# A change to a kernel

A Trainium2 kernel in raw Bass. Each change is traced through the code before it is run; then its result is given, and at the end why.

## The inputs

From the reference program:

~~~python
kernel_name = 'mk_adaln_ffn_d1_seqx_r2_eb3615'
_drawn_inputs = setup_inputs
def setup_inputs(seed: int=0):
    np.random.seed(seed)
    _w = jnp.asarray
    def _rec_inputs():
        import jax
        import jax.numpy as jnp
        _rk = jax.random.key(seed)
        x = -0.0003929 + 0.9999 * jax.random.normal(jax.random.fold_in(_rk, 1), (4, 1024, 512), jnp.float32)
        _lenS = 1024 - jax.random.randint(jax.random.fold_in(_rk, 7), (4,), 0, max(1, 1024 // 4) + 1, jnp.int32)
        _lenS2 = 1024 - jax.random.randint(jax.random.fold_in(_rk, 8), (4,), 0, max(1, 1024 // 4) + 1, jnp.int32)
        itok_B_0_63 = jax.random.randint(jax.random.fold_in(_rk, 11), (4,), 0, 64, jnp.int32)
        return (x, itok_B_0_63)
    x, itok_B_0_63 = _rec_inputs()
    def _L0_cond_setup():
        import jax, jax.numpy as jnp
        import numpy as np
        NUM_CATEGORIES = 64
        INPUT_DIM = 512
        HIDDEN_DIM = 512
        B = 128
        S = 64
        key = jax.random.key(seed)
        kx, kc, kw = jax.random.split(key, 3)
        x = jax.random.normal(kx, (B, S, INPUT_DIM), dtype=jnp.float32)
        cat_ids = jax.random.randint(kc, (B,), 0, NUM_CATEGORIES, dtype=jnp.int32)
        W = 0.02 * jax.random.normal(kw, (NUM_CATEGORIES, INPUT_DIM, HIDDEN_DIM), dtype=jnp.float32)
        b = jnp.zeros((NUM_CATEGORIES, HIDDEN_DIM), dtype=jnp.float32)
        return {'x': x, 'cat_ids': cat_ids, 'W': W, 'b': b}
    _L0_cond_all = _L0_cond_setup()
    _L0_cond_in = {k: v for k, v in _L0_cond_all.items() if k in ('W', 'b')}
    del _L0_cond_all
    def _L0_ffn_setup():
        import math
        import jax, jax.numpy as jnp
        import numpy as np
        B, S, D, F, E = (8, 1024, 512, 2048, 8)
        CAPACITY_FACTOR = 1.0
        key = jax.random.key(seed)
        k1, k2, k3, k4 = jax.random.split(key, 4)
        x = jax.random.normal(k1, (B, S, D), dtype=jnp.float32)
        Wr = jax.random.normal(k2, (D, E), dtype=jnp.float32) * (1.0 / math.sqrt(D))
        W1 = jax.random.normal(k3, (E, D, F), dtype=jnp.float32) * (1.0 / math.sqrt(D))
        W2 = jax.random.normal(k4, (E, F, D), dtype=jnp.float32) * (1.0 / math.sqrt(F))
        return {'x': x, 'Wr': Wr, 'W1': W1, 'W2': W2}
    _L0_ffn_all = _L0_ffn_setup()
    _L0_ffn_in = {k: v for k, v in _L0_ffn_all.items() if k in ('Wr', 'W1', 'W2')}
    del _L0_ffn_all
    return {'x': x, 'itok_B_0_63': itok_B_0_63, 'L0_cond_W': _L0_cond_in['W'], 'L0_cond_b': _L0_cond_in['b'], 'L0_ffn_Wr': _L0_ffn_in['Wr'], 'L0_ffn_W1': _L0_ffn_in['W1'], 'L0_ffn_W2': _L0_ffn_in['W2']}
def setup_inputs(seed=0):
    import zlib
    import numpy as np
    out = dict(_drawn_inputs(seed))
    spreads = {'L0_cond_b': (0.0, 0.1)}
    factors = {}
    for name, (base, spread) in spreads.items():
        noise = np.random.default_rng([zlib.crc32(name.encode()), seed]).standard_normal(out[name].shape)
        drawn = base * np.exp(spread * noise) if base else spread * noise
        out[name] = jnp.asarray(drawn.astype(out[name].dtype))
    for name, factor in factors.items():
        out[name] = (out[name] * factor).astype(out[name].dtype)
    return out
~~~

## The kernel

This version passes the check below. Parts that the changes do not touch are left out, as marked.

~~~python
import concourse.bass as bass
from concourse import mybir
from contextlib import ExitStack
def moe_kernel(nc, x, x_t, cat, cond_w, cond_wt, cond_b, w_r, w_1, w_2, out, h_rows):
    f32, f32r = mybir.dt.float32, mybir.dt.float32r
    bf16, f16, u32 = mybir.dt.bfloat16, mybir.dt.float16, mybir.dt.uint32
    ALU = mybir.AluOpType
    ACTF = mybir.ActivationFunctionType
    AX = mybir.AxisListType
    P = 128
    TOKENS, D = x.shape
    E = w_r.shape[1]
    F = w_1.shape[2]
    CATS = cond_w.shape[0]
    BATCH = cat.shape[1]
    CAP = TOKENS // E
    DK = D // P
    CH = 512
    TPC = CH // P
    NCH = TOKENS // CH
    NT = TOKENS // P
    CPB = NCH // BATCH
    SB = CAP // P
    FT = F // P
# ... lines 25 to 37 stand in the diff
    Q = 6
    SKIP = 2 * TOKENS
    ctx = ExitStack()
    with ctx:
        def sb(name, shape, dt):
            return ctx.enter_context(nc.sbuf_tensor(name, shape, dt))
        def sem(name):
            return ctx.enter_context(nc.semaphore(name))
        stage = sb("stage", [P, 4, DK, CH], f32)
        w1s = sb("w1_split", [P, 2, 2, DK, CH], f32r)
        w2s = sb("w2_split", [P, 2, 2, DK, CH], f32r)
        xts = sb("xt_split", [P, 4, 2, DK, CH], f32r)
# ... lines 50 to 84 stand in the diff
        tok_all = sb("tok_all", [P, E, SB], u32)
        put_all = sb("put_all", [P, E, SB], u32)
        p_low = sb("p_low", [P, E, SB], f32)
        p_all = sb("p_all", [P, E, SB], f32)
        p_cur = sb("p_cur", [P, SB], f32)
        y_ps = ctx.enter_context(nc.psum_tensor("y_ps", [P, SB, D], f32))
        acc_ps = ctx.enter_context(nc.psum_tensor("acc_ps", [P, 2, CH], f32))
# ... lines 92 to 101 stand in the diff
        s_brow = [sem(f"bias_rows{b}_loaded") for b in range(BATCH)]
        s_x0 = [sem(f"first_xt_block{k}") for k in range(DK)]
# ... lines 104 to 111 stand in the diff
        s_wlo = sem("cond_lo_done")
        s_lt = sem("logits_t_done")
        s_ltc = sem("logits_t_copied")
        s_lg = sem("logits_done")
        s_diff = sem("diff_done")
        s_exp = sem("exp_done")
        s_oh = sem("onehot_done")
        s_rank = sem("rank_done")
        s_sel = sem("select_done")
        s_tab = sem("table_step_done")
# ... lines 122 to 139 left out
        s_hg = [sem(f"h_gathered{n}") for n in range(SB)]
# ... lines 141 to 150 left out
        def _(sp):
            def load_w1(e, q, slot):
                sp.dma_start(stage[:, slot, :, :],
                             w1_v[:, bass.ds(e, 1), :, q * CH:(q + 1) * CH].rearrange("p o k f -> p (o k) f")
                             ).then_inc(s_stage[slot], 16)
            def load_w2(n, slot):
                sp.dma_start(stage[:, 2 + slot, :, :],
                             w2_v[:, bass.ds(n, 1), :, :].rearrange("p o k d -> p (o k) d")
                             ).then_inc(s_stage[2 + slot], 16)
            sp.dma_start(cat_sb[0:1, :], cat).then_inc(s_cat, 16)
            sp.wait_ge(s_cat, 16)
            cats = [sp.value_load(cat_sb[0:1, b:b + 1], min_val=0, max_val=CATS - 1) for b in range(BATCH)]
            def cond_view(b):
                return cond_w[bass.ds(cats[b], 1), :, :].rearrange("o (k p) h -> p (o k) h", p=P)
            for k in range(DK):
                sp.dma_start(stage[:, 1, k, :], cond_view(0)[:, k, :]).then_inc(s_w0[k], 16)
            def load_cond_wt(b):
                sp.dma_start(stage[:, 0, :, :], cond_wt[bass.ds(cats[b], 1), :, :].rearrange(
                    "o (p k) d -> p (o k) d", p=P)).then_inc(s_stage[0], 16)
            def load_xt(c):
                sp.dma_start(stage[:, 2 + c % 2, :, :], xt_v[:, :, c * CH:(c + 1) * CH]
                             ).then_inc(s_stage[2 + c % 2], 16)
            def copy_x(b):
                n = TOKENS // BATCH
                sp.dma_start(out[b * n:(b + 1) * n, :], x[b * n:(b + 1) * n, :]).then_inc(s_keep, 16)
            load_xt(1)
            def load_bias_rows(b):
                sp.dma_start(b_rows[:, b, :], cond_b[bass.ds(cats[b], 1), :].to_broadcast([P, D])
                             ).then_inc(s_brow[b], 16)
# ... lines 180 to 207 stand in the diff
                sp.wait_ge(s_accf, TPC * (NCH - 1) + t + 1)
                sp.dma_start(h_v[:, NCH - 1, t, :], rows[:, (NCH - 1) % 2, t, :]).then_inc(s_hlast, 16)
            def load_later(e, q):
                later = q + 2
                sp.wait_ge(s_w1lo, e * (2 * QN) + 2 * (q + 1))
                load_w1(e + later // QN, later % QN, q % 2)
                sp.wait_ge(s_w2lo, e * (2 * QN) + 2 * (q + 1))
                load_w2(e * QN + later, q % 2)
            for s in range(SB):
                sp.wait_ge(s_hg[s], 16)
            with sp.Fori(0, E - 1) as e:
                for q in range(QN):
                    load_later(e, q)
            for q in range(QN - 2):
                load_later(E - 1, q)
            sp.wait_ge(s_w1lo, 2 * (E * QN - 1))
            sp.sem_inc(s_stage[0], 16)
            sp.wait_ge(s_w2lo, 2 * (E * QN - 1))
            sp.sem_inc(s_stage[2], 16)
        @block.gpsimd
# ... lines 228 to 234 stand in the diff
            nc.gpsimd.memset(count[:, 0, :], 0.0).then_inc(s_mask, 1)
            pool.wait_ge(s_mask, 6)
            nc.gpsimd.affine_select(out=ident[:, :], in_=ident[:, :], compare_op=ALU.not_equal, fill=1.0,
                                    base=0, pattern=[[-1, P]], channel_multiplier=1).then_inc(s_mask, 1)
            nc.gpsimd.affine_select(out=before[:, :], in_=before[:, :], compare_op=ALU.is_gt, fill=0.0,
# ... lines 240 to 246 stand in the diff
            nc.gpsimd.iota(payload[:, :, 1], pattern=[[0, NT]], base=0, channel_multiplier=1,
                           allow_small_or_imprecise_dtypes=True).then_inc(s_mask, 1)
            for c in range(NCH - 1):
                pool.wait_ge(s_accf, TPC * (c + 1))
                pool.dma_start(h_v[:, c, :, :], rows[:, c % 2, :, :]).then_inc(s_hst[c % 2], 16)
            def gather(which, source, e, done):
                for s in range(SB):
# ... lines 254 to 258 left out
            pool.wait_ge(s_hst[0], 16 * (NCH // 2))
            pool.wait_ge(s_hst[1], 16 * (NCH // 2 - 1))
            pool.wait_ge(s_hlast, 16 * TPC)
            gather(0, h_rows, 0, s_hg)
            gather(1, x, 0, [s_xg] * SB)
            pool.wait_ge(s_tp, DK)
            gather(0, h_rows, 1, s_hg)
            pool.wait_ge(s_keep, 16 * BATCH)
            for e in range(E):
                for s in range(SB):
# ... lines 269 to 273 left out
                for s in range(SB):
                    pool.wait_ge(s_y, SB * e + s + 2)
                    pool.indirect_dma_start(
                        out=out, out_offset=bass.IndirectOffsetOnAxis(ap=put_all[:, e, s:s + 1], axis=0),
                        in_=rows[:, 1, s, :], in_offset=None,
                        bounds_check=TOKENS - 1, oob_is_err=False).then_inc(s_put, 16)
                pool.wait_ge(s_put, 16 * SB * (e + 1))
                if e + 1 < E:
# ... lines 282 to 297 stand in the diff
                else:
                    act.wait_ge(s_stage[1], 16 * b)
                if b >= 2:
# ... lines 301 to 316 stand in the diff
                nc.scalar.activation(w1s[:, slot, HI, ks, :], stage[:, slot, ks, :], ACTF.Copy
                                     ).then_inc(s_w1hi, 1)
            def split_w2(half, stage_count, slot):
                act.wait_ge(s_stage[2 + slot], stage_count)
                ks = slice(2 * half, 2 * half + 2)
                nc.scalar.activation(w2s[:, slot, HI, ks, :], stage[:, 2 + slot, ks, :], ACTF.Copy
                                     ).then_inc(s_w2hi, 1)
# ... lines 324 to 341 stand in the diff
                    exps(CHOOSE.index(n))
                if n in SPLIT_W1:
                    split_w1(SPLIT_W1.index(n), 16 * (A_LOADS[0] + 1), 0)
                if n in SPLIT_W2:
                    split_w2(SPLIT_W2.index(n), 16 * (A_LOADS[2] + 1), 0)
            def split_xe(n, par, k, bank):
                act.wait_ge(s_tp, n + 1)
                nc.scalar.activation(xts[:, par, HI, k, :], bank, ACTF.Copy).then_inc(s_xehi, 1)
            for k in range(DK):
                split_xe(k, 0, k, y_ps[:, k, :])
            with act.Fori(0, E // 2) as pair:
                for par in range(2):
                    for j in range(FT):
                        q, m = j // QF, j % QF
                        tile = pair * (2 * FT) + par * FT + j
                        act.wait_ge(s_acc, NT + 1 + tile)
                        nc.scalar.activation(hts[:, j % 2, HI, :], acc_ps[:, j % 2, :], ACTF.Relu
                                             ).then_inc(s_hhi, 1)
                        slot = (q + 1) % 2
                        full = pair * (16 * QN) + 16 * ((par * QN + q + 1) // 2 + 1)
                        if m < 2:
                            split_w1(m, full + 16 * A_LOADS[slot], slot)
                        else:
                            split_w2(m - 2, full + 16 * A_LOADS[2 + slot], slot)
                        if FT // 2 - 2 <= j < FT // 2 - 2 + DK:
                            k = j - (FT // 2 - 2)
                            split_xe(pair * (2 * DK) + (par + 1) * DK + k, 1 - par, k, tp_ps[:, k % 2, :])
        @block.vector
        def _(dve):
            chained = [0]
            def then(ins):
# ... lines 373 to 394 stand in the diff
                    dve.wait_ge(s_hst[c % 2], 16 * (c // 2))
                dve.wait_ge(s_acc, n + 1)
                if n % (TPC * CPB) == 0:
                    dve.wait_ge(s_brow[c // CPB], 16)
# ... lines 399 to 448 stand in the diff
                dve.wait_ge(s_w1hi, count)
                ks = slice(2 * half, 2 * half + 2)
                nc.vector.tensor_tensor(w1s[:, slot, LO, ks, :], stage[:, slot, ks, :],
                                        w1s[:, slot, HI, ks, :].bitcast(f32), ALU.subtract).then_inc(s_w1lo, 1)
            def split_w2(half, count, slot):
                dve.wait_ge(s_w2hi, count)
                ks = slice(2 * half, 2 * half + 2)
                nc.vector.tensor_tensor(w2s[:, slot, LO, ks, :], stage[:, 2 + slot, ks, :],
# ... lines 457 to 463 stand in the diff
                                                    table[:, :, :, 1].rearrange(by_e), ALU.mult, ALU.add))
                then(nc.vector.tensor_copy(tok_all[:, :, :], tok_f[:, :, :]))
                then(nc.vector.tensor_scalar(hole[:, :, :], table[:, :, :, 2].rearrange(by_e), -float(SKIP),
                                             float(SKIP), ALU.mult, ALU.add))
                then(nc.vector.tensor_tensor(put_all[:, :, :], tok_f[:, :, :], hole[:, :, :], ALU.add))
                then(nc.vector.tensor_tensor(p_low[:, :, :], table[:, :, :, 4].rearrange(by_e),
# ... lines 470 to 487 stand in the diff
                            split_cond(b, k)
                if n in CHOOSE:
# ... lines 490 to 497 stand in the diff
                    split_w2(SPLIT_W2.index(n), SPLIT_W2.index(n) + 1, 0)
                if n == FILL[-1] + 1:
                    make_tables()
            def split_xe(n, par, k, bank):
                dve.wait_ge(s_xehi, n + 1)
                nc.vector.tensor_tensor(xts[:, par, LO, k, :], bank,
                                        xts[:, par, HI, k, :].bitcast(f32), ALU.subtract).then_inc(s_xelo, 1)
            for k in range(DK):
                split_xe(k, 0, k, y_ps[:, k, :])
            dve.wait_ge(s_idx, 1)
            dve.sem_inc(s_y, 1)
            with dve.Fori(0, E // 2) as pair:
                for par in range(2):
                    e = pair * 2 + par
                    for j in range(FT):
                        q, m = j // QF, j % QF
                        tile = pair * (2 * FT) + par * FT + j
                        dve.wait_ge(s_hhi, tile + 1)
                        nc.vector.scalar_tensor_tensor(hts[:, j % 2, LO, :], acc_ps[:, j % 2, :], 0.0,
                                                       hts[:, j % 2, HI, :].bitcast(f32), ALU.max, ALU.subtract
                                                       ).then_inc(s_accf, 1)
                        slot = (q + 1) % 2
                        halves = pair * (4 * QN) + 2 * (par * QN + q + 1)
                        if m < 2:
                            split_w1(m, halves + m + 1, slot)
                        else:
                            split_w2(m - 2, halves + m - 1, slot)
                        if FT // 2 - 2 <= j < FT // 2 - 2 + DK:
                            k = j - (FT // 2 - 2)
                            split_xe(pair * (2 * DK) + (par + 1) * DK + k, 1 - par, k, tp_ps[:, k % 2, :])
                    dve.wait_ge(s_y, e * SB + 1)
                    nc.vector.tensor_copy(p_cur[:, :], p_all[:, bass.ds(e, 1), :].rearrange("p o s -> p (o s)")
                                          ).then_inc(s_pcur, 1)
                    dve.wait_ge(s_pcur, e + 1)
                    dve.wait_ge(s_xg, e * 64 + 64)
                    for s in range(SB):
                        dve.wait_ge(s_f2, e * SB + s + 1)
                        nc.vector.scalar_tensor_tensor(rows[:, 1, s, :], y_ps[:, s, :], p_cur[:, s:s + 1],
                                                       rows[:, 1, s, :], ALU.mult, ALU.add).then_inc(s_y, 1)
# ... lines 537 to 603 stand in the diff
                for k in range(DK):
                    if n == 0:
                        pe.wait_ge(s_wlo, k + 1)
                    for a, w in PARTS:
                        last = nc.tensor.matmul(cond_ps[n % 3], xts[:, c % 4, a, k, t * P:(t + 1) * P],
                                                w2s[:, (c // CPB) % 2, w, k, :],
                                                start=(k == 0 and (a, w) == (HI, HI)),
                                                stop=(k == DK - 1 and (a, w) == (LO, HI)))
                last.then_inc(s_acc, 1)
            def keep_warm(times):
                for _ in range(times):
                    nc.tensor.matmul(acc_ps[:, 1, :], ones[:, :], zeros[:, :], start=True, stop=True)
            pe.wait_ge(s_mask, 2)
            keep_warm(KEEP_FIRST)
            for n in range(NT):
                cond_tile(n // TPC, n % TPC)
                if n == 0:
                    pe.wait_ge(s_mask, 12)
# ... lines 622 to 629 stand in the diff
                    by_token(CHOOSE.index(n))
                if n in PLACE:
                    rank_of(PLACE.index(n))
            def transpose_block(bank, s, k):
                return nc.tensor.transpose(bank[:, s * P:(s + 1) * P], rows[:, 0, s, k * P:(k + 1) * P], ident[:, :])
            pe.wait_ge(s_accf, NT)
            keep_warm(KEEP_GATHER)
            for s in range(SB):
                pe.wait_ge(s_hg[s], 16)
                for k in range(DK):
                    last = transpose_block(y_ps[:, k, :], s, k)
                    if s == SB - 1:
                        last.then_inc(s_tp, 1)
                if s < SB - 1:
                    keep_warm(KEEP_BLOCK)
            with pe.Fori(0, E // 2) as pair:
                for par in range(2):
                    def second(j):
                        slot, kk = (j // QF) % 2, j % QF
                        tile = pair * (2 * FT) + par * FT + j
                        if kk == 0:
                            pe.wait_ge(s_w2lo, pair * (4 * QN) + 2 * (par * QN + j // QF + 1))
                        if j == 0:
                            pe.wait_ge(s_y, pair * (2 * SB) + par * SB + 1)
                        pe.wait_ge(s_accf, NT + 1 + tile)
                        for s in range(SB):
                            for a, w in PARTS:
                                last = nc.tensor.matmul(y_ps[:, s, :], hts[:, j % 2, a, s * P:(s + 1) * P],
                                                        w2s[:, slot, w, kk, :],
                                                        start=(j == 0 and (a, w) == (HI, HI)),
                                                        stop=(j == FT - 1 and (a, w) == (LO, HI)))
                            if j == FT - 1:
                                last.then_inc(s_f2, 1)
                    for j in range(FT):
                        slot, jj = (j // QF) % 2, j % QF
                        tile = pair * (2 * FT) + par * FT + j
                        if jj == 0:
                            pe.wait_ge(s_w1lo, pair * (4 * QN) + 2 * (par * QN + j // QF + 1))
                        pe.wait_ge(s_accf, NT - 1 + tile)
                        for k in range(DK):
                            if j == 0:
                                pe.wait_ge(s_xelo, pair * (2 * DK) + par * DK + k + 1)
                            for w, a in PARTS:
                                last = nc.tensor.matmul(acc_ps[:, j % 2, :], w1s[:, slot, w, k, jj * P:(jj + 1) * P],
# ... lines 674 to 676 left out
                        last.then_inc(s_acc, 1)
                        if FT // 2 - 2 <= j < FT // 2 - 2 + DK:
                            k = j - (FT // 2 - 2)
                            if k == 0:
                                pe.wait_ge(s_rows, pair * 2 + par + 1)
                            pe.wait_ge(s_xelo, pair * (2 * DK) + (par + 1) * DK + k - 1)
                            for s in range(SB):
                                last = transpose_block(tp_ps[:, k % 2, :], s, k)
                            last.then_inc(s_tp, 1)
# ... lines 686 to 714 left out
~~~

## The check

Each version is built for the chip and then run in the instruction-level simulator with its race detector on. The run must end, and the outputs must be finite and agree with the reference within bounds. A version can fail by a data race, a semaphore race, a deadlock, NaN or inf, wrong values, a read of memory that it has not written, or a refusal by the build. The simulator fills memory that was never written with NaN and refuses most reads of bytes that still belong to an earlier tile.

## Change 1, to the kernel above

~~~diff
--- before.py
+++ after.py
@@ -25,13 +25,16 @@
     QF = CH // P
     QN = F // CH
     HI, LO = 0, 1
-    ROUTE = [3, 5, 7, 9] + [TPC * (c - 1) for c in range(4, NCH)]
-    CHOOSE = [n + 1 for n in ROUTE]
-    PLACE = [n + 2 for n in ROUTE]
-    FILL = [n + 4 for n in ROUTE]
-    PRODUCT = [ROUTE[CPB * b] - (2 if b > 1 else 1) for b in range(BATCH)]
-    SPLIT_X = [None, (1, 1, 2, 2), (4, 4, 5, 5), (6, 6, 7, 7)] + [range(TPC * (c - 2), TPC * (c - 1)) for c in range(4, NCH)]
-    SPLIT_W = [None, (4, 5, 6, 6)] + [tuple(2 * TPC * (b - 1) + n for n in (1, 3, 3, 4)) for b in range(2, BATCH)]
+    TPB = TPC * CPB
+    G = 32
+    M_TURN = [1, 7, 13, 19]
+    M_SUM = [2, 8, 14, 20]
+    ROUTE = [3, 4, 9, 10, 15, 17, 22, 24]
+    CHOOSE = [5, 11, 18, 25]
+    PLACE = [6, 13, 20, 27]
+    FILL = [8, 15, 22, 29]
+    SPLIT_X = [None, (1, 2), (5, 6), (7, 8), (11, 13), (12, 14), (17, 18), (19, 21)]
+    SPLIT_W = [None, (4, 5, 6, 6)] + [tuple(2 * TPC * (b - 1) + n for n in (1, 3, 3, 5)) for b in range(2, BATCH)]
     KEEP_FIRST, KEEP_GATHER, KEEP_BLOCK = 22, 20, 2
     SPLIT_W1 = [NT - 8, NT - 5]
     SPLIT_W2 = [NT - 4, NT - 2]
@@ -50,35 +53,35 @@
         hts = xts[:, 2, 0, :, :].rearrange("p (r s) c -> p r s c", r=2)
         rows = sb("rows", [P, 2, TPC, D], f32)
         b_rows = sb("b_rows", [P, BATCH, D], f32)
-        select = sb("select", [P, 2, TPC, CAP], bf16)
-        logits_t = sb("logits_t", [16, 2, CH], f32)
+        select = sb("select", [P, TPB, CAP], bf16)
+        logits_t = sb("logits_t", [P, 2, CH], f32)
         ident = sb("ident", [P, P], f32)
         iota_c = sb("iota_c", [P, CAP], f16)
         before = sb("before", [P, P], bf16)
         ones = sb("ones", [P, P], bf16)
-        wr16 = sb("wr16", [P, DK, 16], f32)
+        wr32 = sb("wr32", [P, DK, G], f32)
+        fold = sb("fold", [P, E], f32)
+        m32 = sb("m32", [P, 2, DK, G], f32)
         b_col = sb("b_col", [P, BATCH, DK], f32)
         cat_sb = sb("cat_sb", [1, BATCH], mybir.dt.int32)
-        m_split = sb("m_split", [P, DK, 16], f32r)
-        bias16 = sb("bias16", [16, 2], f32)
+        bias_g = sb("bias_g", [P, 2], f32)
         zeros = sb("zeros", [P, CH], bf16)
-        first_e = sb("first_e", [P, TPC, E], f32)
-        lg = sb("lg", [P, TPC, E], f32)
-        top = sb("top", [P, TPC], f32)
-        diff = sb("diff", [P, 2, TPC, E], f32)
-        score = sb("score", [P, TPC, E], f32)
-        best = sb("best", [P, TPC], f32)
-        onehot = sb("onehot", [P, 2, TPC, E], bf16)
+        first_e = sb("first_e", [P, TPB, E], f32)
+        top = sb("top", [P, TPB], f32)
+        diff = sb("diff", [P, TPB, E], f32)
+        score = sb("score", [P, TPB, E], f32)
+        best = sb("best", [P, TPB], f32)
+        onehot = sb("onehot", [P, TPB, E], bf16)
         count = sb("count", [P, 2, E], bf16)
         added = sb("added", [P, E], f32)
-        expo = sb("expo", [P, 2, TPC, E], f32)
-        total = sb("total", [P, TPC], f32)
-        prob = sb("prob", [P, TPC], f32)
-        rest = sb("rest", [P, TPC], f32)
+        expo = sb("expo", [P, TPB, E], f32)
+        total = sb("total", [P, TPB], f32)
+        prob = sb("prob", [P, TPB], f32)
+        rest = sb("rest", [P, TPB], f32)
         payload = sb("payload", [P, NT, Q], bf16)
-        packed = sb("packed", [P, 2, TPC, E, Q], bf16)
-        ranks = sb("ranks", [P, TPC, E], f32)
-        rank = sb("rank", [P, TPC], f32)
+        packed = sb("packed", [P, TPB, E, Q], bf16)
+        ranks = sb("ranks", [P, TPB, E], f32)
+        rank = sb("rank", [P, TPB], f32)
         table = sb("table", [P, SB, E, Q], f32)
         tok_f = sb("tok_f", [P, E, SB], f32)
         hole = sb("hole", [P, E, SB], f32)
@@ -92,10 +95,11 @@
         tp_ps = ctx.enter_context(nc.psum_tensor("tp_ps", [P, 2, CH], f32))
         cond_ps = [acc_ps[:, 0, :], acc_ps[:, 1, :], tp_ps[:, 1, :]]
         table_ps = y_ps[:, 0, 0:SB * E * Q].rearrange("p (s n) -> p s n", s=SB)
-        tok_ps = y_ps[:, 1, 0:TPC * 16].rearrange("p (t s) -> p t s", t=TPC)
-        rank_ps = y_ps[:, 2, 0:TPC * E]
+        tok_ps = y_ps[:, 1, 0:TPB * E].rearrange("p (t e) -> p t e", t=TPB)
+        rank_ps = y_ps[:, 2, 0:TPB * E]
         m_ps = y_ps[:, 3, 0:DK * E].rearrange("p (m e) -> p m e", m=DK)
-        bias_ps = y_ps[0:16, 3, DK * E:DK * E + 1]
+        bias_ps = y_ps[:, 3, DK * E:DK * E + 1]
+        turn_ps = tp_ps[:, 0, :]
         s_cat = sem("cat_loaded")
         s_const = sem("small_loaded")
         s_wr0 = sem("wr_zeroed")
@@ -104,8 +108,11 @@
         s_w0 = [sem(f"first_cond_block{k}") for k in range(DK)]
         s_stage = [sem(f"stage{n}_full") for n in range(4)]
         s_mask = sem("masks_made")
+        s_turn = sem("m_turned")
+        s_turnc = sem("m_turned_copied")
         s_m = sem("m_product_done")
-        s_msplit = sem("m_split_done")
+        s_mcopy = sem("m_copied")
+        s_fold = sem("fold_made")
         s_xhi = sem("xt_hi_done")
         s_xlo = sem("xt_lo_done")
         s_whi = sem("cond_hi_done")
@@ -180,28 +187,32 @@
             load_bias_rows(0)
             load_cond_wt(0)
             sp.wait_ge(s_wr0, 1)
-            sp.dma_start(wr16[:, :, 0:E], w_r.rearrange("(p k) e -> p k e", p=P)).then_inc(s_const, 16)
+            sp.dma_start(wr32[:, :, 0:E], w_r.rearrange("(p k) e -> p k e", p=P)).then_inc(s_const, 16)
             for b in range(BATCH):
                 sp.dma_start(b_col[:, b, :], cond_b[bass.ds(cats[b], 1), :].rearrange("o (p k) -> p (o k)", p=P)
                              ).then_inc(s_const, 16)
             for b in range(1, BATCH):
-                sp.wait_ge(s_xlo, DK * (CPB * b - 1))
+                sp.wait_ge(s_xlo, 2 * (CPB * b - 1) + DK - 2)
+                sp.wait_ge(s_lt, CPB * b - 1)
                 load_xt(CPB * b)
                 sp.wait_ge(s_wlo, DK * b)
                 sp.dma_start(stage[:, 1, :, :], cond_view(b)).then_inc(s_stage[1], 16)
-                sp.wait_ge(s_m, b)
+                sp.wait_ge(s_turn, b)
                 load_cond_wt(b)
-                sp.wait_ge(s_xlo, DK * CPB * b)
+                sp.wait_ge(s_xlo, 2 * CPB * b + DK - 2)
+                sp.wait_ge(s_lt, CPB * b)
                 load_xt(CPB * b + 1)
                 load_bias_rows(b)
                 copy_x(b)
-            sp.wait_ge(s_m, BATCH)
+            sp.wait_ge(s_turn, BATCH)
             load_w1(0, 0, 0)
-            sp.wait_ge(s_xlo, DK * (NCH - 1))
+            sp.wait_ge(s_xlo, 2 * (NCH - 1) + DK - 2)
+            sp.wait_ge(s_lt, NCH - 1)
             load_w2(0, 0)
             sp.wait_ge(s_wlo, DK * BATCH)
             load_w1(0, 1, 1)
-            sp.wait_ge(s_xlo, DK * NCH)
+            sp.wait_ge(s_xlo, 2 * NCH + DK - 2)
+            sp.wait_ge(s_lt, NCH)
             load_w2(1, 1)
             copy_x(0)
             for t in range(TPC):
@@ -228,7 +239,8 @@
         def _(pool):
             nc.gpsimd.memset(ones[:, :], 1.0).then_inc(s_mask, 1)
             nc.gpsimd.memset(zeros[:, :], 0.0).then_inc(s_mask, 1)
-            nc.gpsimd.memset(wr16[:, :, :], 0.0).then_inc(s_wr0, 1)
+            nc.gpsimd.memset(wr32[:, :, :], 0.0).then_inc(s_wr0, 1)
+            nc.gpsimd.memset(m32[:, :, :, :], 0.0).then_inc(s_wr0, 1)
             nc.gpsimd.memset(ident[:, :], 0.0).then_inc(s_mask, 1)
             nc.gpsimd.memset(before[:, :], 1.0).then_inc(s_mask, 1)
             nc.gpsimd.memset(payload[:, :, :], 1.0).then_inc(s_mask, 1)
@@ -240,7 +252,7 @@
                                     base=0, pattern=[[1, P]], channel_multiplier=-1).then_inc(s_mask, 1)
             nc.gpsimd.iota(iota_c[:, :], pattern=[[1, CAP]], base=0, channel_multiplier=0,
                            allow_small_or_imprecise_dtypes=True).then_inc(s_mask, 1)
-            nc.gpsimd.iota(first_e[:, :, :], pattern=[[0, TPC], [-1, E]], base=E, channel_multiplier=0,
+            nc.gpsimd.iota(first_e[:, :, :], pattern=[[0, TPB], [-1, E]], base=E, channel_multiplier=0,
                            allow_small_or_imprecise_dtypes=True).then_inc(s_mask, 1)
             nc.gpsimd.iota(payload[:, :, 0], pattern=[[1, NT]], base=0, channel_multiplier=0,
                            allow_small_or_imprecise_dtypes=True).then_inc(s_mask, 1)
@@ -282,16 +294,17 @@
                     gather(1, x, e + 1, [s_xg] * SB)
         @block.scalar
         def _(act):
-            def split_xt(c, k):
-                if c == 0:
-                    act.wait_ge(s_x0[k], 16)
-                else:
-                    slot = 2 + c % 2
-                    act.wait_ge(s_stage[slot], 16 * ((c + 1) // 2))
+            def split_xt(c, h):
+                slot = 2 + c % 2
+                act.wait_ge(s_stage[slot], 16 * ((c + 1) // 2))
                 if c >= 4:
                     act.wait_ge(s_acc, TPC * (c - 3))
-                nc.scalar.activation(xts[:, c % 4, HI, k, :], stage[:, 2 + c % 2, k, :], ACTF.Copy
+                ks = slice(2 * h, 2 * h + 2)
+                nc.scalar.activation(xts[:, c % 4, HI, ks, :], stage[:, slot, ks, :], ACTF.Copy
                                      ).then_inc(s_xhi, 1)
+            def split_first(k):
+                act.wait_ge(s_x0[k], 16)
+                nc.scalar.activation(xts[:, 0, HI, k, :], stage[:, 2, k, :], ACTF.Copy).then_inc(s_xhi, 1)
             def split_cond(b, k):
                 if b == 0:
                     act.wait_ge(s_w0[k], 16)
@@ -301,16 +314,19 @@
                     act.wait_ge(s_acc, TPC * CPB * (b - 1))
                 nc.scalar.activation(w2s[:, b % 2, HI, k, :], stage[:, 1, k, :], ACTF.Copy
                                      ).then_inc(s_whi, 1)
+            def copy_turned(b):
+                act.wait_ge(s_turn, b + 1)
+                if b >= 1:
+                    act.wait_ge(s_lg, b)
+                nc.scalar.activation(logits_t[:, 1, :], turn_ps, ACTF.Copy).then_inc(s_turnc, 1)
             def copy_logits(c):
-                act.wait_ge(s_msplit, c // CPB + 1)
+                act.wait_ge(s_mcopy, c // CPB + 1)
                 act.wait_ge(s_lt, c + 1)
-                if c >= 2:
-                    act.wait_ge(s_lg, c - 1)
-                nc.scalar.activation(logits_t[:, c % 2, :], tp_ps[0:16, 0, :], ACTF.Identity,
-                                     bias=bias16[:, (c // CPB) % 2:(c // CPB) % 2 + 1]).then_inc(s_ltc, 1)
-            def exps(c):
-                act.wait_ge(s_diff, c + 1)
-                nc.scalar.activation(expo[:, c % 2, :, :], diff[:, c % 2, :, :], ACTF.Exp).then_inc(s_exp, 1)
+                nc.scalar.activation(logits_t[:, c % 2, :], turn_ps, ACTF.Identity,
+                                     bias=bias_g[:, (c // CPB) % 2:(c // CPB) % 2 + 1]).then_inc(s_ltc, 1)
+            def exps(b):
+                act.wait_ge(s_diff, b + 1)
+                nc.scalar.activation(expo[:, :, :], diff[:, :, :], ACTF.Exp).then_inc(s_exp, 1)
             def split_w1(half, stage_count, slot):
                 act.wait_ge(s_stage[slot], stage_count)
                 ks = slice(2 * half, 2 * half + 2)
@@ -324,18 +340,20 @@
             for k in range(DK):
                 act.dma_start(stage[:, 2, k, :], xt_v[:, k, 0:CH]).then_inc(s_x0[k], 16)
             for k in range(DK):
-                split_xt(0, k)
+                split_first(k)
             for k in range(DK):
                 split_cond(0, k)
             for n in range(NT):
                 for c in range(1, NCH):
-                    for k in range(DK):
-                        if SPLIT_X[c][k] == n:
-                            split_xt(c, k)
+                    for h in range(2):
+                        if SPLIT_X[c][h] == n:
+                            split_xt(c, h)
                 for b in range(1, BATCH):
                     for k in range(DK):
                         if SPLIT_W[b][k] == n:
                             split_cond(b, k)
+                if n in M_TURN:
+                    copy_turned(M_TURN.index(n))
                 if n in ROUTE:
                     copy_logits(ROUTE.index(n))
                 if n in CHOOSE:
@@ -373,22 +391,25 @@
                 chained[0] += 1
                 ins.then_inc(s_dve, 1)
                 dve.wait_ge(s_dve, chained[0])
-            def split_xt(c, k):
-                dve.wait_ge(s_xhi, DK * c + k + 1)
-                nc.vector.tensor_tensor(xts[:, c % 4, LO, k, :], stage[:, 2 + c % 2, k, :],
-                                        xts[:, c % 4, HI, k, :].bitcast(f32), ALU.subtract).then_inc(s_xlo, 1)
+            def split_xt(c, h):
+                dve.wait_ge(s_xhi, DK + 2 * (c - 1) + h + 1)
+                ks = slice(2 * h, 2 * h + 2)
+                nc.vector.tensor_tensor(xts[:, c % 4, LO, ks, :], stage[:, 2 + c % 2, ks, :],
+                                        xts[:, c % 4, HI, ks, :].bitcast(f32), ALU.subtract).then_inc(s_xlo, 1)
+            def split_first(k):
+                dve.wait_ge(s_xhi, k + 1)
+                nc.vector.tensor_tensor(xts[:, 0, LO, k, :], stage[:, 2, k, :],
+                                        xts[:, 0, HI, k, :].bitcast(f32), ALU.subtract).then_inc(s_xlo, 1)
             def split_cond(b, k):
                 dve.wait_ge(s_whi, DK * b + k + 1)
                 nc.vector.tensor_tensor(w2s[:, b % 2, LO, k, :], stage[:, 1, k, :],
                                         w2s[:, b % 2, HI, k, :].bitcast(f32), ALU.subtract).then_inc(s_wlo, 1)
-            def split_m(b):
+            def copy_m(b):
                 dve.wait_ge(s_m, b + 1)
-                then(nc.vector.tensor_copy(m_split[:, :, 0:E], m_ps))
-                nc.vector.tensor_tensor(m_split[:, :, E:2 * E], m_ps, m_split[:, :, 0:E].bitcast(f32),
-                                        ALU.subtract)
                 if b >= 2:
                     dve.wait_ge(s_ltc, CPB * (b - 1))
-                nc.vector.tensor_copy(bias16[:, b % 2:b % 2 + 1], bias_ps).then_inc(s_msplit, 1)
+                nc.vector.tensor_copy(m32[:, b % 2, :, 0:E], m_ps)
+                nc.vector.tensor_copy(bias_g[:, b % 2:b % 2 + 1], bias_ps).then_inc(s_mcopy, 1)
             def store_h(c, t):
                 n = TPC * c + t
                 if t == 0 and c >= 2:
@@ -399,50 +420,48 @@
                 nc.vector.tensor_tensor(rows[:, c % 2, t, :], cond_ps[n % 3], b_rows[:, c // CPB, :],
                                         ALU.add).then_inc(s_accf, 1)
             def wide(v):
-                return v.unsqueeze(2).to_broadcast([P, TPC, E])
-            def choose(c):
-                par = c % 2
-                dve.wait_ge(s_lg, c + 1)
-                then(nc.vector.tensor_reduce(lg[:, :, :], tok_ps.rearrange("p t (s e) -> p t e s", s=2),
-                                             AX.X, ALU.add))
-                then(nc.vector.tensor_reduce(top[:, :], lg[:, :, :], AX.X, ALU.max))
-                if c >= 2:
-                    dve.wait_ge(s_exp, c - 1)
+                return v.unsqueeze(2).to_broadcast([P, TPB, E])
+            def choose(b):
+                dve.wait_ge(s_lg, b + 1)
+                then(nc.vector.tensor_reduce(top[:, :], tok_ps, AX.X, ALU.max))
+                if b >= 1:
+                    dve.wait_ge(s_exp, b)
                 chained[0] += 1
-                nc.vector.tensor_tensor(diff[:, par, :, :], lg[:, :, :], wide(top[:, :]), ALU.subtract
+                nc.vector.tensor_tensor(diff[:, :, :], tok_ps, wide(top[:, :]), ALU.subtract
                                         ).then_inc(s_diff, 1)
                 chained[0] -= 1
-                dve.wait_ge(s_diff, c + 1)
-                then(nc.vector.scalar_tensor_tensor(score[:, :, :], diff[:, par, :, :], 0.0, first_e[:, :, :],
+                dve.wait_ge(s_diff, b + 1)
+                then(nc.vector.scalar_tensor_tensor(score[:, :, :], diff[:, :, :], 0.0, first_e[:, :, :],
                                                     ALU.is_equal, ALU.mult))
                 then(nc.vector.tensor_reduce(best[:, :], score[:, :, :], AX.X, ALU.max))
-                then(nc.vector.tensor_tensor(onehot[:, par, :, :], score[:, :, :], wide(best[:, :]), ALU.is_equal))
-                then(nc.vector.tensor_reduce(added[:, :], onehot[:, par, :, :].rearrange("p t e -> p e t"),
+                if b >= 1:
+                    dve.wait_ge(s_rank, b)
+                then(nc.vector.tensor_tensor(onehot[:, :, :], score[:, :, :], wide(best[:, :]), ALU.is_equal))
+                then(nc.vector.tensor_reduce(added[:, :], onehot[:, :, :].rearrange("p t e -> p e t"),
                                              AX.X, ALU.add))
-                nc.vector.tensor_tensor(count[:, 1 - par, :], count[:, par, :], added[:, :], ALU.add
+                nc.vector.tensor_tensor(count[:, 1 - b % 2, :], count[:, b % 2, :], added[:, :], ALU.add
                                         ).then_inc(s_oh, 1)
-            def place(c):
-                par = c % 2
-                tiles = slice(TPC * c, TPC * (c + 1))
-                dve.wait_ge(s_exp, c + 1)
-                then(nc.vector.tensor_reduce(total[:, :], expo[:, par, :, :], AX.X, ALU.add))
+            def place(b):
+                tiles = slice(TPB * b, TPB * (b + 1))
+                dve.wait_ge(s_exp, b + 1)
+                then(nc.vector.tensor_reduce(total[:, :], expo[:, :, :], AX.X, ALU.add))
                 then(nc.vector.reciprocal(prob[:, :], total[:, :]))
                 then(nc.vector.tensor_copy(payload[:, tiles, 3], prob[:, :]))
                 then(nc.vector.tensor_tensor(rest[:, :], prob[:, :], payload[:, tiles, 3], ALU.subtract))
                 then(nc.vector.tensor_copy(payload[:, tiles, 4], rest[:, :]))
                 then(nc.vector.tensor_tensor(payload[:, tiles, 5], rest[:, :], payload[:, tiles, 4], ALU.subtract))
-                if c >= 2:
-                    dve.wait_ge(s_tab, c - 1)
-                nc.vector.tensor_tensor(packed[:, par, :, :, :],
-                                        onehot[:, par, :, :].unsqueeze(3).to_broadcast([P, TPC, E, Q]),
-                                        payload[:, tiles, :].unsqueeze(2).to_broadcast([P, TPC, E, Q]),
+                if b >= 1:
+                    dve.wait_ge(s_tab, b)
+                nc.vector.tensor_tensor(packed[:, :, :, :],
+                                        onehot[:, :, :].unsqueeze(3).to_broadcast([P, TPB, E, Q]),
+                                        payload[:, tiles, :].unsqueeze(2).to_broadcast([P, TPB, E, Q]),
                                         ALU.mult)
-                dve.wait_ge(s_rank, c + 1)
-                then(nc.vector.tensor_tensor(ranks[:, :, :], rank_ps.rearrange("p (t e) -> p t e", t=TPC),
-                                             onehot[:, par, :, :], ALU.mult))
+                dve.wait_ge(s_rank, b + 1)
+                then(nc.vector.tensor_tensor(ranks[:, :, :], rank_ps.rearrange("p (t e) -> p t e", t=TPB),
+                                             onehot[:, :, :], ALU.mult))
                 then(nc.vector.tensor_reduce(rank[:, :], ranks[:, :, :], AX.X, ALU.add))
-                for t in range(TPC):
-                    last = nc.vector.tensor_scalar(select[:, par, t, :], iota_c[:, :], rank[:, t:t + 1], None,
+                for t in range(TPB):
+                    last = nc.vector.tensor_scalar(select[:, t, :], iota_c[:, :], rank[:, t:t + 1], None,
                                                    ALU.is_equal)
                 last.then_inc(s_sel, 1)
             def split_w1(half, count, slot):
@@ -457,7 +476,7 @@
                                         w2s[:, slot, HI, ks, :].bitcast(f32), ALU.subtract).then_inc(s_w2lo, 1)
             def make_tables():
                 by_e = "p s e -> p e s"
-                dve.wait_ge(s_tab, NCH)
+                dve.wait_ge(s_tab, BATCH)
                 then(nc.vector.tensor_copy(table[:, :, :, :].rearrange("p s e q -> p s (e q)"),
                                            table_ps))
                 then(nc.vector.scalar_tensor_tensor(tok_f[:, :, :], table[:, :, :, 0].rearrange(by_e), float(P),
@@ -470,18 +489,21 @@
                                              table[:, :, :, 5].rearrange(by_e), ALU.add))
                 nc.vector.tensor_tensor(p_all[:, :, :], table[:, :, :, 3].rearrange(by_e), p_low[:, :, :],
                                         ALU.add).then_inc(s_idx, 1)
+            then(nc.vector.memset(fold[:, :], 0.0))
+            dve.wait_ge(s_mask, 12)
+            for g in range(DK):
+                last = nc.vector.tensor_copy(fold[g * G:g * G + E, :], ident[g * G:g * G + E, g * G:g * G + E])
+            last.then_inc(s_fold, 1)
             for k in range(DK):
-                split_xt(0, k)
+                split_first(k)
             for k in range(DK):
                 split_cond(0, k)
             for n in range(NT):
                 store_h(n // TPC, n % TPC)
-                if n == 0:
-                    dve.wait_ge(s_mask, 12)
                 for c in range(1, NCH):
-                    for k in range(DK):
-                        if SPLIT_X[c][k] == n:
-                            split_xt(c, k)
+                    for h in range(2):
+                        if SPLIT_X[c][h] == n:
+                            split_xt(c, h)
                 for b in range(1, BATCH):
                     for k in range(DK):
                         if SPLIT_W[b][k] == n:
@@ -490,8 +512,8 @@
                     choose(CHOOSE.index(n))
                 if n in PLACE:
                     place(PLACE.index(n))
-                if n in PRODUCT:
-                    split_m(PRODUCT.index(n))
+                if n in M_SUM:
+                    copy_m(M_SUM.index(n))
                 if n in SPLIT_W1:
                     split_w1(SPLIT_W1.index(n), SPLIT_W1.index(n) + 1, 0)
                 if n in SPLIT_W2:
@@ -537,67 +559,78 @@
         @block.tensor
         def _(pe):
             PARTS = ((HI, HI), (HI, LO), (LO, HI))
-            def m_product(b):
+            def m_turn(b):
                 pe.wait_ge(s_stage[0], 16 * (b + 1))
                 if b == 0:
                     pe.wait_ge(s_const, 16 * (BATCH + 1))
+                    pe.wait_ge(s_wr0, 2)
                 else:
-                    pe.wait_ge(s_msplit, b)
+                    pe.wait_ge(s_ltc, CPB * b)
+                    pe.wait_ge(s_mcopy, b)
+                for k in range(DK):
+                    nc.tensor.matmul(turn_ps[k * G:(k + 1) * G, :], wr32[:, k, :], stage[:, 0, k, :],
+                                     start=True, stop=True)
+                for k in range(DK):
+                    last = nc.tensor.matmul(bias_ps[k * G:(k + 1) * G, :], wr32[:, k, :], b_col[:, b, k:k + 1],
+                                            start=True, stop=True)
+                last.then_inc(s_turn, 1)
+            def m_sum(b):
+                pe.wait_ge(s_turnc, b + 1)
+                if b == 0:
+                    pe.wait_ge(s_fold, 1)
                 for m in range(DK):
-                    for k in range(DK):
-                        nc.tensor.matmul(m_ps[:, m, :], stage[:, 0, k, m * P:(m + 1) * P], wr16[:, k, 0:E],
-                                         start=(k == 0), stop=(k == DK - 1))
-                for k in range(DK):
-                    last = nc.tensor.matmul(bias_ps, wr16[:, k, :], b_col[:, b, k:k + 1],
-                                            start=(k == 0), stop=(k == DK - 1))
+                    last = nc.tensor.matmul(m_ps[:, m, :], logits_t[:, 1, m * P:(m + 1) * P], fold[:, :],
+                                            start=True, stop=True)
                 last.then_inc(s_m, 1)
             def route(c):
-                pe.wait_ge(s_msplit, c // CPB + 1)
-                pe.wait_ge(s_xlo, DK * (c + 1))
+                pe.wait_ge(s_mcopy, c // CPB + 1)
                 if c >= 1:
+                    pe.wait_ge(s_stage[2 + c % 2], 16 * ((c + 1) // 2))
+                if c % CPB:
                     pe.wait_ge(s_ltc, c)
                 for k in range(DK):
-                    for part in (HI, LO):
-                        last = nc.tensor.matmul(tp_ps[0:16, 0, :], m_split[:, k, :], xts[:, c % 4, part, k, :],
-                                                start=(k == 0 and part == HI), stop=(k == DK - 1 and part == LO))
+                    last = nc.tensor.matmul(turn_ps[k * G:(k + 1) * G, :], m32[:, (c // CPB) % 2, k, :],
+                                            stage[:, 2 + c % 2, k, :], start=True, stop=True)
                 last.then_inc(s_lt, 1)
-            def by_token(c):
-                pe.wait_ge(s_ltc, c + 1)
-                if c >= 1:
-                    pe.wait_ge(s_oh, c)
-                for t in range(TPC):
-                    last = nc.tensor.transpose(tok_ps[:, t, :], logits_t[:, c % 2, t * P:(t + 1) * P],
-                                               ident[0:16, 0:16])
+            def by_token(b):
+                pe.wait_ge(s_ltc, CPB * (b + 1))
+                if b >= 1:
+                    pe.wait_ge(s_oh, b)
+                for t in range(TPB):
+                    last = nc.tensor.matmul(tok_ps[:, t, :], logits_t[:, t // TPC, (t % TPC) * P:(t % TPC + 1) * P],
+                                            fold[:, :], start=True, stop=True)
                 last.then_inc(s_lg, 1)
-            def rank_of(c):
-                pe.wait_ge(s_oh, c + 1)
-                if c >= 1:
-                    pe.wait_ge(s_sel, c)
-                nc.tensor.matmul(rank_ps, before[:, :], onehot[:, c % 2, :, :].rearrange("p t e -> p (t e)"),
+            def rank_of(b):
+                pe.wait_ge(s_oh, b + 1)
+                if b >= 1:
+                    pe.wait_ge(s_sel, b)
+                nc.tensor.matmul(rank_ps, before[:, :], onehot[:, :, :].rearrange("p t e -> p (t e)"),
                                  start=True, stop=False)
-                for t in range(TPC - 1):
-                    later = TPC - 1 - t
+                for t in range(TPB - 1):
+                    later = TPB - 1 - t
                     nc.tensor.matmul(rank_ps[:, (t + 1) * E:], ones[:, :],
-                                     onehot[:, c % 2, t:t + 1, :].to_broadcast([P, later, E]),
+                                     onehot[:, t:t + 1, :].to_broadcast([P, later, E]),
                                      start=False, stop=False)
                 nc.tensor.matmul(rank_ps, ones[:, :],
-                                 count[:, c % 2, :].unsqueeze(1).to_broadcast([P, TPC, E]),
+                                 count[:, b % 2, :].unsqueeze(1).to_broadcast([P, TPB, E]),
                                  start=False, stop=True).then_inc(s_rank, 1)
-            def fill_table(c):
-                pe.wait_ge(s_sel, c + 1)
-                for t in range(TPC):
+            def fill_table(b):
+                pe.wait_ge(s_sel, b + 1)
+                for t in range(TPB):
                     for s in range(SB):
-                        last = nc.tensor.matmul(table_ps[:, s, :], select[:, c % 2, t, s * P:(s + 1) * P],
-                                                packed[:, c % 2, t, :, :].rearrange("p e q -> p (e q)"),
-                                                start=False, stop=(c, t, s) == (NCH - 1, TPC - 1, SB - 1))
+                        last = nc.tensor.matmul(table_ps[:, s, :], select[:, t, s * P:(s + 1) * P],
+                                                packed[:, t, :, :].rearrange("p e q -> p (e q)"),
+                                                start=False, stop=(b, t, s) == (BATCH - 1, TPB - 1, SB - 1))
                 last.then_inc(s_tab, 1)
             def open_table():
                 nc.tensor.matmul(table_ps.rearrange("p s n -> p (s n)"), ones[:, :], zeros[:, 0:SB * E * Q],
                                  start=True, stop=False)
             def cond_tile(c, t):
                 n = TPC * c + t
-                if t == 0 and n > 0:
-                    pe.wait_ge(s_xlo, DK * (c + 1))
+                if n == 0:
+                    pe.wait_ge(s_xlo, DK)
+                elif t == 0:
+                    pe.wait_ge(s_xlo, DK + 2 * c)
                     pe.wait_ge(s_wlo, DK * (c // CPB + 1))
                 if n >= 3:
                     pe.wait_ge(s_accf, n - 2)
@@ -622,8 +655,10 @@
                     open_table()
                 if n in FILL:
                     fill_table(FILL.index(n))
-                if n in PRODUCT:
-                    m_product(PRODUCT.index(n))
+                if n in M_TURN:
+                    m_turn(M_TURN.index(n))
+                if n in M_SUM:
+                    m_sum(M_SUM.index(n))
                 if n in ROUTE:
                     route(ROUTE.index(n))
                 if n in CHOOSE:
~~~

### Trace

1. The diff in order, with TOKENS 4096, D 512, E 8, BATCH 4, so NCH 8, CPB 2, TPB 8, NT 32.
 - Schedule lists: M_TURN, M_SUM and ROUTE are new; CHOOSE, PLACE and FILL become per batch; SPLIT_X becomes halves.
 - SBUF: `select`, `onehot`, `packed`, `diff`, `expo` become one buffer of 8 tiles; `logits_t` gets 128 partitions; `wr32`, `fold`, `m32`, `bias_g` are new.
 - PSUM: `tok_ps` reshaped, `rank_ps`, `bias_ps` resized; `turn_ps` is tp_ps bank 0.
 - Semaphores: s_turn, s_turnc, s_mcopy, s_fold are added.
 - SP: reload waits use s_xlo in halves, s_lt and s_turn.
 - Pool: one more memset on s_wr0; a wider first_e.
 - ACT: half splits, `copy_turned`, per-batch `exps`.
 - DVE: fold, `copy_m`, per-batch `choose` and `place`.
 - PE: `m_turn`, `m_sum`, `route` from stage, `by_token` through fold.

2. Space, in bytes per partition. stage, w1s and w2s are 98304; xts 65536; rows 16384; b_rows 8192; select 8192; logits_t 4096: 200704. ident, iota_c, before, ones 2048; wr32, fold, m32, b_col, cat_sb, bias_g 1656; zeros 1024: 205432. first_e through rest 1376; payload, packed, ranks, rank 1440; table through p_cur 1552: 209800. Usable SBUF is about 212992, so about 3 KiB remains, with only a few small tensors to pad.

3. Arithmetic. `turn_ps[k * G:(k + 1) * G, :]` receives `wr32[:, k, :]` (128x32) against `stage[:, 0, k, :]` (128x512), so partition 32k+e holds the partial for hidden rows p*4+k. `fold[g*32+e, e]` is 1, so `m_sum` adds the four groups into m_ps[d, m, e]. The d block m matches the k of `m32[:, ..., k, :]` in `route`. The bias is a partial per group too, added before fold, so it is counted once.
 Is any read byte unwritten? wr32 is zeroed before its DMA (`sp.wait_ge(s_wr0, 1)`), m32 is zeroed by the second memset, and PE waits s_wr0 for 2 in `m_turn(0)`. Each quadrant of turn_ps gets all 32 rows, so logits_t is full on 128 partitions.

4. Legality. Outputs start at partitions 0, 32, 64, 96 with 32 columns. The Trainium skill's TensorE page makes the output's start partition the column tile and lists these four starts. Its PSUM page lets column tiles share a bank on disjoint partitions. Each output is at most 512 fp32. The fold copies start at equal partitions in ident and fold.
 `start=True` on bias_ps and m_ps clears bits in bank 3, but every matmul there is single-shot. table_ps is alone in bank 0, opened once; rank_ps is alone in bank 2. No accumulation is cut.

5. turn_ps and logits_t slot 1 have two users. For batch b, `m_turn(b)` waits `s_ltc >= 2b`, so earlier logits have left turn_ps. `copy_turned(b)` waits `s_lg >= b`, so by_token(b-1) has read both slots. `m_sum` waits s_turnc. `route(2b)` and `copy_logits(2b)` wait `s_mcopy >= b + 1`, after m_sum. route(2b+1) waits `s_ltc >= 2b+1`. For b=2: ltc 4, lg 2, turnc 3, mcopy 3. Slot 0 needs no own wait, because copy_turned(b) precedes copy_logits(2b) on ACT (13 before 15). m32 and bias_g slot b%2 are rewritten after `s_ltc >= 2(b-1)`, when both routes of batch b-2 are copied.

6. Stage reuse. s_xlo is 4 after chunk 0 and nominally 4+2c after chunk c. load_xt(2b) waits 4b, load_xt(2b+1) 4b+2, load_w2 16 and 18: all match. s_lt covers route's reads. route(c) waits 16*((c+1)//2): 16 for c=1,2, 32 for c=3,4, 64 for c=7. route(0) has no stage wait, but cond_tile(0) waited `s_xlo >= 4`, which follows the s_x0 loads.

7. The nominal count assumes chunks split in order, but SPLIT_X has chunk 4 at (11, 13) and chunk 5 at (12, 14). The actual increments are (4,0)=11, (5,0)=12, (4,1)=13, (5,1)=14. Does the wait for 12 let something through before (4,1)?
 - DVE at 12 waits for (5,0) at `DK + 2*4 + 0 + 1` = 13, which needs ACT's (4,1) at n=13. ACT can reach it: exps(1) at 11 needs only DVE n=11, load_xt(5) needs route(3) at 10, and (4,1) is the first item of n=13. There is no cycle. DVE's (4,1) then asks 12, already met with the right data.
 - PE at n=16 waits `s_xlo >= 12`, too early alone. The next line waits `s_wlo >= 12`; its twelfth increment is split_cond(2,3) at n=13, after (4,1) on DVE. route(4) at 15 also waited `s_mcopy >= 3`, from copy_m(2) at n=14.
 - SP's load_xt(6) waits s_xlo 12, also too early, then `s_lt >= 5`. That is route(4), itself behind copy_m(2). DVE is strict FIFO by the Trainium skill's PSUM page, so both chunk 4 reads precede it, including ACT's through s_xhi 13.
 Chunks 6 (17, 18) and 7 (19, 21) are in order. The irregularity is covered by other waits.

8. Single-buffered routing. `diff` is rewritten after `s_exp >= b`. `expo` is rewritten after s_diff b+1, which on DVE follows place(b-1) (6 before 11, 13 before 18, 20 before 25). `onehot` waits `s_rank >= b`, which also protects count[1 - b%2]. `packed` waits `s_tab >= b`, and `select` is written later in the same place. rank_ps waits s_sel b; tok_ps waits s_oh b. Bank 3 waits s_mcopy before the next m_turn.

9. Rank counts: for t=0 the output is columns 8..63 with later=7, 56 columns; for t=6 it is 56..63 with later=1. Count per partition is at most 32, exact in bf16.

10. Deadlock along the queues.
 - n=1..3: m_turn(0) needs s_const 80 (five DMAs); ACT copies at 1; m_sum and copy_m at 2; route(0) at 3, which releases load_xt(2) for its split at 5.
 - n=9: ACT's split_cond(2,0) needs SP past `s_lt >= 3`, route(2) on PE at 9, which needs copy_m(1) at DVE 8 and nothing from ACT at 9.
 - n=13: m_turn(2) needs s_turn 2, s_wlo 8, s_ltc 4, all earlier. DVE's place(1) waits rank_of(1), later on PE at 13, which needs only s_oh 2 and s_sel 1.
 - n=17: split_cond(3,0) needs s_lt 5 from 15.
 - n=19: m_turn(3) needs s_turn 3 and s_ltc 6 from 17; copy_turned(3) needs by_token(2) at 18.
 - n=20: DVE's place(2) precedes copy_m(3) and waits rank_of(2), which on PE follows m_sum(3); that waits only ACT n=19.
 - n=24..30: route(7), by_token(3) at 25, place(3) at 27, fill(3) at 29, and make_tables at 30 with `s_tab >= BATCH`.
 - Weights: load_w1 after s_turn 4 (n=19) serves SPLIT_W1 at 24; load_w2 after s_lt 7 (n=22) serves 28.

11. DVE startup: moving `s_mask >= 12` ahead of the splits delays them, but Pool's twelve increments wait on nothing else. fold's memset is chained through s_dve before the copies.

12. No fault stands. The riskiest access is the reload of stage slot 2 with chunk 6, whose s_xlo count is early; `sp.wait_ge(s_lt, CPB * b - 1)` closes it through route(4) and s_mcopy, as s_wlo does for cond_tile at 16. The forecast is a pass, with remaining doubt over builder limits on column-tiled fp32 matmuls and tight router ties.

Verdict before the run: it passes the check (chance of passing: 85 in 100).

### Result

The version passed the check. It also gave the right result on a Trainium2 chip.

## Why change 1 passed

A near version deadlocked:

~~~text
DeadlockException: Deadlock detected!
simulate(): machine quiescent with 16 timeline(s) still parked — deadlock:
  core 0 I-1219: parked on SemWait { wait: SyncWait { sync_type: semaphore, id: 125, ant_name: Some("xt_hi_done"), wait_mode: sem_ge_imm, wait_value: Some(11), wait_reg: None }, receive_overhead_ns: 7 }
  core 0 I-153: parked on SemWait { wait: SyncWait { sync_type: semaphore, id: 129, ant_name: Some("logits_t_done"), wait_mode: sem_ge_imm, wait_value: Some(3), wait_reg: None }, receive_overhead_ns: 0 }
[cut]
~~~

From that version to this one:

~~~diff
--- before.py
+++ after.py
@@ -34,5 +34,5 @@
     PLACE = [6, 13, 20, 27]
     FILL = [8, 15, 22, 29]
-    SPLIT_X = [None, (1, 2), (4, 5), (6, 7)] + [(TPC * (c - 2), TPC * (c - 2) + 2) for c in range(4, NCH)]
+    SPLIT_X = [None, (1, 2), (5, 6), (7, 8), (11, 13), (12, 14), (17, 18), (19, 21)]
     SPLIT_W = [None, (4, 5, 6, 6)] + [tuple(2 * TPC * (b - 1) + n for n in (1, 3, 3, 5)) for b in range(2, BATCH)]
     KEEP_FIRST, KEEP_GATHER, KEEP_BLOCK = 22, 20, 2
~~~

The easiest place to break is the first split of chunk 4, since the new router reads `stage` itself. SP reloads slot 2 with chunk 4 only after `sp.wait_ge(s_lt, CPB * b - 1)`, which is 3 for b=2: `route(2)`, at n=9 on PE. That route waits `s_mcopy` for 2, from `copy_m(1)` at n=8 on DVE.

In the near version chunk 4 splits at (8, 10). At n=8 DVE runs its splits before `copy_m`, and `split_xt(4, 0)` waits `s_xhi` for `DK + 2 * (c - 1) + h + 1` = 11. ACT's own `split_xt(4, 0)` must supply that and waits `s_stage[2]` for 32, which is `load_xt(4)`. The ring closes: SP, PE, DVE, ACT, SP.

The message shows two links: `xt_hi_done` at 11, and `logits_t_done` at 3. The second is likely SP, because ACT is held at n=8, before `copy_logits(2)`. The rest is cut, so the other links come from the code.

`SPLIT_X` with `(11, 13)` keeps it right: DVE reaches the split after `copy_m(1)`, and `route(2)` has already been issued. The rule comes from the code: on in-order queues, a wait must not precede on its queue the instruction that its own producer needs.

The trace in hindsight. The forecast was right. One slip stands in step 1: it calls `ROUTE` new, but the version before already has a `ROUTE` list with one entry per chunk, and the change only gives it other values. Nothing later rests on that. Step 10 decided it: its n=9 line follows `s_lt >= 3` to `route(2)` and to "copy_m(1) at DVE 8", the same chain that the near version closes into a ring. It followed that chain for `split_cond(2,0)` and did not apply it to `split_xt(4,0)` at 11, the split whose move from 8 to 11 opens the ring (the diff also moves splits of chunks 2, 3, 6 and 7). Step 12 named the chunk 6 reload as riskiest, whereas the near run points to the chunk 4 split. The recounts hold: 209800 bytes, increments 11 to 14 in step 7, SP's waits 4b and 4b+2. The result settles the doubts about column-tiled fp32 matmuls and router ties, for the tested inputs, in the simulator and on the chip.

To carry over. When a buffer's reload is made to wait for a new reader, follow each split of that buffer from its load through the reader's own producers, and check that none of them stands behind that split on an in-order queue.
